# A change to a kernel

A Trainium2 kernel in raw Bass. Each change is traced through the code before it is run; then its result is given, and at the end why.

## The inputs

From the reference program:

~~~python
kernel_name = 'mk_xattn_seq_d1_seqx_r2_f32fa6'
~~~

The reference program's inputs, by name, type and shape:

~~~text
x: float32 [2, 2048, 640]
ctx_768: float32 [2, 128, 384]
L0_xattn_Wq: float32 [640, 640]
L0_xattn_Wk: float32 [384, 640]
L0_xattn_Wv: float32 [384, 640]
L0_xattn_Wq_ca: float32 [4, 640]
L0_xattn_Wk_ca: float32 [384, 640]
L0_xattn_Wv_ca: float32 [384, 640]
L0_xattn_Wout: float32 [640, 640]
L0_xattn_b_out: float32 [640]
~~~

## The kernel

This version passes the check below. Parts that the changes do not touch are left out, as marked.

~~~python
import numpy as np
import concourse.bass as bass
from concourse import mybir
from contextlib import ExitStack
F32, F32R = mybir.dt.float32, mybir.dt.float32r
ALU, ACT, AX = mybir.AluOpType, mybir.ActivationFunctionType, mybir.AxisListType
P = 128
B, S, H = 2, 2048, 640
NH, D = 8, 80
CAD = 384
NT = 4
NK = P - NT
SCALE = float(D) ** -0.5
TILES = S // P
KT = H // P
CT = CAD // P
SETS, R = 2, 4
BANK = 512
SLOTS = 32
HALF = H // 2
GROUPS = TILES // 2
G2 = 2 * P
YW = (NT - 1) * NH
YC = 2 * YW + 1
CW = 2 * NK + NH * NT
STRIDE = 1096
MMW = KT * STRIDE
PAIRS = SETS * TILES * R // 2
EW = 2 * CAD
BUFS = 3
# ... lines 31 to 37 stand in the diff
def head_pieces():
    return [[(h, max(h * D, j * P) - j * P, min((h + 1) * D, (j + 1) * P) - j * P) for h in range(NH)
             if h * D < (j + 1) * P and (h + 1) * D > j * P] for j in range(KT)]
def head_strips(pieces):
    before = [max([h * D - j * P for j in range(KT) for p in pieces[j] if p[0] == h] + [0]) for h in range(NH)]
    after = [max(P - D - (h * D - j * P) for j in range(KT) for p in pieces[j] if p[0] == h) for h in range(NH)]
    at = [before[0]]
    for h in range(1, NH):
        at.append(at[-1] + D + max(after[h - 1], before[h]))
    return at, at[-1] + D + max(after[NH - 1], 0)
def gather_pairs():
    index = np.linspace(0, CAD - 1, S).astype(np.int64)
    assert (index == (np.arange(S) * (CAD - 1)) // (S - 1)).all()
# ... lines 51 to 56 left out
def mm_at(j, k):
    if k == 0:
        return j * STRIDE, CW
    width = [3 * NK + YW * (len(y_left(a, j)) + len(y_right(a, j))) for a in range(2)]
    return j * STRIDE + CW + (width[0] if k == 2 else 0), width[k - 1]
def ps_at(j, k):
    return 0 if k == 0 else YW * (2 - len(y_left(k - 1, j)))
def s_at(j, h):
    k = 1 + h // 3 if h < 6 else 0
    at = mm_at(j, k)[0] + (YW * len(y_left(k - 1, j)) if k else 0)
# ... lines 67 to 73 stand in the diff
    ctx = ExitStack()
    with ctx:
        def sb(name, shape, dt=F32):
            return ctx.enter_context(nc.sbuf_tensor(name, shape, dt))
        def sem(name):
            return ctx.enter_context(nc.semaphore(name))
        ident = sb("ident", [P, P])
        one = sb("one", [P, 1])
        headmask = sb("headmask", [P, KT, NH])
        wca = sb("wca", [P, KT, NH, NT])
        sel = sb("sel", [P, len(pairs), P])
        with nc.sbuf_tensor("wv_in", [P, 2, CT, H], F32) as wv_in:
            pass
        wo_hi = sb("wo_hi", [P, KT, H], F32R)
        with nc.sbuf_tensor("wo_in", [P, KT, H], F32) as wo_in:
            pass
        wo_lo = sb("wo_lo", [P, KT, H], F32R)
# ... lines 91 to 97 stand in the diff
            pass
        mm_lo = sb("mm_lo", [P, MMW], F32R)
        raw1 = sb("raw1", [P, KT * SETS, R, P])
        xin = sb("xin", [P, 2, H])
        with nc.sbuf_tensor("kT", [P, NH, B * P], F32) as kT:
            pass
        ex = sb("ex", [P, 2, NH, P])
        gs = sb("gs", [P, 2, NH, SLOTS])
        as_ = sb("as_", [P, CT, NH, SLOTS])
        mpart = sb("mpart", [P, CT, SETS, R, TILES])
        mraw = sb("mraw", [P, CT * NH])
        caT = sb("caT", [P, CT, B, NT])
# ... lines 110 to 122 left out
        p2 = sb("p2", [P, CT, NH * NT])
        p2x = sb("p2x", [P, TILES, NH * NT])
        with (nc.sbuf_tensor("ctx_tok", [P, B, CAD], F32) as ctx_tok, nc.sbuf_tensor("ctxT", [P, CT, B, P], F32) as ctxT):
            pass
        with nc.sbuf_tensor("ns0", [P, R, CAD], F32) as ns0:
            pass
        aTm = sb("aTm", [P, R, CAD], F32R)
        with nc.sbuf_tensor("e", [P, BUFS, EW], F32) as e:
            pass
        with (nc.sbuf_tensor("xT_used", [P, H], F32), nc.sbuf_tensor("tmp", [P, YW, NH, 2], F32) as tmp,
              nc.sbuf_tensor("tmp_rest", [P, H - 2 * NH * YW + H], F32), nc.sbuf_tensor("bias", [P, H], F32) as bias):
# ... lines 134 to 136 left out
        with (nc.sbuf_tensor("wqT", [P, NH, H], F32) as wqT, nc.sbuf_tensor("wk_in", [P, 2, CT, H], F32) as wk_in,
              nc.sbuf_tensor("wq_in", [P, KT, H], F32) as wq_in, nc.sbuf_tensor("wqca_in", [NT, H], F32) as wqca_in,
              nc.sbuf_tensor("v_ca", [B * NT, H], F32) as v_ca):
            pass
        with (nc.sbuf_tensor("pT_hi", [P, NH, G2], F32R) as pT_hi, nc.sbuf_tensor("pT_lo", [P, NH, G2], F32R) as pT_lo,
              nc.sbuf_tensor("oT_hi", [P, KT, G2], F32R) as oT_hi, nc.sbuf_tensor("oT_lo", [P, KT, G2], F32R) as oT_lo,
              nc.sbuf_tensor("res", [P, 2, H], F32) as res):
# ... lines 144 to 147 left out
        PS = ctx.enter_context(nc.psum_tensor("PS", [P, 8, BANK], F32))
        def flat(first, banks=2):
            return PS[:, first:first + banks, :].rearrange("p b n -> p (b n)")
        def slot(T, k):
            return (3 * T + k) % 4
        def s_ps(T, h):
            k = 1 + h // 3 if h < 6 else 0
            at = (2 * YW + h % 3 * NK) if k else (h - 6) * NK
# ... lines 156 to 158 left out
        def y_ps(T, k):
            at = slot(T, k) * BANK
# ... lines 161 to 163 left out
        def y_to(i, k, lo):
            at = lo * (YW + 1)
            return ybuf[:, i].rearrange("p (a q) d -> p a q d", a=2)[:, :, 2 * (k - 1):2 * k, at:at + YW]
        def mm_two(half, j, h):
            at, step = s_at(j, h), s_at(j, h + 1) - s_at(j, h)
# ... lines 169 to 172 left out
        def mm_heads(half, j, k):
            at = s_at(j, (6, 0, 3)[k])
            n = 2 if k == 0 else 3
            return half[:, at:at + n * NK].rearrange("p (h k) -> p h k", h=n)
        def mm_g(half):
            return half[:, :].rearrange("p (j n) -> p j n", j=KT)[:, :, 2 * NK:CW]
        def y_runs(j):
            runs = []
            for k in range(2):
                at, w = mm_at(j, k + 1)
                if y_left(k, j):
                    runs.append((at, y_left(k, j)))
                if y_right(k, j):
                    runs.append((at + w - YW * len(y_right(k, j)), y_right(k, j)))
            return runs
        YRUNS = [(j, at, hs) for j in range(KT) for at, hs in y_runs(j)]
# ... lines 189 to 194 stand in the diff
        ident0, ident_made, mask_made, sel_made, vs_zero = sem("ident0"), sem("ident_made"), sem("mask_made"), sem("sel_made"), sem("vs_zero")
        dve_zero, ex_zero, aTs_zero = sem("dve_zero"), sem("ex_zero"), sem("aTs_zero")
        wqca_in_s, ctx_in_s, wk_in_s, wv_in_s, wout_in_s = (sem("wqca_loaded"), sem("ctx_loaded"), sem("wk_loaded"), sem("wv_loaded"),
                                                            sem("wout_loaded"))
        wq_in_s = [sem("wq_loaded0"), sem("wq_loaded1")]
        bias_in = sem("bias_loaded")
        wca_ps, wca_made, ctxT_ps, ctxT_made, caT_made = sem("wca_ps"), sem("wca_made"), sem("ctxT_ps"), sem("ctxT_made"), sem("caT_made")
        kT_ps, kT_made, wqT_ps, wqT_made = sem("kT_ps"), sem("kT_made"), sem("wqT_ps"), sem("wqT_made")
        raw_ps, raw1_made, mmh_made, mml_made, ca0_made = sem("raw_ps"), sem("raw1_made"), sem("mmh_made"), sem("mml_made"), sem("ca0_made")
        v_ps, v_made, vca_in = sem("v_ps"), sem("v_made"), sem("vca_in")
        vsh_made, vsl_made, woh_made, wo_made = sem("vsh_made"), sem("vsl_made"), sem("woh_made"), sem("wo_made")
        wd_made, wdh_made, wdl_made, mmgh_made, mmy_made = sem("wd_made"), sem("wdh_made"), sem("wdl_made"), sem("mmgh_made"), sem("mmy_made")
        x_in = [sem("x_in0"), sem("x_in1")]
        xT_ps, xTh_made, xTl_made = sem("xT_ps"), sem("xTh_made"), sem("xTl_made")
        sc_ps, neg_made, exp_made, yh_made, yl_made = sem("sc_ps"), sem("neg_made"), sem("exp_made"), sem("yh_made"), sem("yl_made")
        gsh_made, gs_made, gT_ps, gT_made = sem("gsh_made"), sem("gs_made"), sem("gT_ps"), sem("gT_made")
        rinv_made, norm_made = sem("rinv_made"), sem("norm_made")
        ex_out, ex_in = [sem("ex_out0"), sem("ex_out1")], [sem("ex_in0"), sem("ex_in1")]
        ones_made, aTm_zero, aTm_ps, aTm_made, ash_made, as_made = (sem("ones_made"), sem("aTm_zero"), sem("aTm_ps"), sem("aTm_made"),
                                                                    sem("ash_made"), sem("as_made"))
        mx_ps, mx_made, mraw_made, asm_hi, asm_made = sem("mx_ps"), sem("mx_made"), sem("mraw_made"), sem("asm_hi"), sem("asm_made")
        aT_ps, aTa_made, aTd_made = sem("aT_ps"), sem("aTa_made"), sem("aTd_made")
        sT_ps, e_made, eha_made, ehd_made, elo_made, pv_done = (sem("sT_ps"), sem("e_made"), sem("eha_made"), sem("ehd_made"),
                                                                sem("elo_made"), sem("pv_done"))
        nsa_made, nsd_made, nT_ps, rl_made, tmp_made, s2_made = (sem("nsa_made"), sem("nsd_made"), sem("nT_ps"), sem("rl_made"),
                                                                 sem("tmp_made"), sem("s2_made"))
# ... lines 221 to 226 stand in the diff
        stored = [sem("stored0"), sem("stored1")]
        block = ctx.enter_context(nc.Block())
        x_rows = x.rearrange("b s n -> (b s) n")
        out_rows = out.rearrange("b s n -> (b s) n")
        @block.sync
        def _(sp):
            def load_x(b, i):
                sp.dma_start(xin[:, i % 2, :], x_rows[b * S + i * P:b * S + (i + 1) * P, :]).then_inc(x_in[i % 2], 16)
            sp.dma_start(wqca_in[:, :], wqca).then_inc(wqca_in_s, 16)
            sp.dma_start(ctx_tok[:, :, :], ctx_in.rearrange("b t n -> t b n")).then_inc(ctx_in_s, 16)
            for w, t in ((wk, 0), (wkca, 1)):
                sp.dma_start(wk_in[:, t], w.rearrange("(c p) n -> p c n", p=P)).then_inc(wk_in_s, 16)
# ... lines 239 to 243 left out
            for w, t in ((wv, 0), (wvca, 1)):
                sp.dma_start(wv_in[:, t], w.rearrange("(c p) n -> p c n", p=P)).then_inc(wv_in_s, 16)
            sp.wait_ge(v_made, 3)
            sp.dma_start(wo_in[:, :, :], wout.rearrange("(j p) n -> p j n", p=P)).then_inc(wout_in_s, 16)
            for b in range(B):
                sp.dma_start(v_tok[NK:P, b, :], v_ca[b * NT:(b + 1) * NT, :]).then_inc(vca_in, 16)
            for b in range(B):
                for i in range(TILES):
                    T = b * TILES + i
                    if i >= 1:
                        sp.wait_ge(xT_ps, T)
# ... lines 255 to 258 left out
                    if i >= 1:
                        sp.wait_ge(norm_made, T)
                        sp.dma_start(ex_kept[b, i - 1], ex[:, (i - 1) % 2].rearrange("p h k -> p (h k)")).then_inc(ex_out[(i - 1) % 2], 16)
                sp.wait_ge(xT_ps, (b + 1) * TILES)
                load_x(b, 1)
                sp.wait_ge(norm_made, (b + 1) * TILES)
                sp.dma_start(ex_kept[b, TILES - 1], ex[:, (TILES - 1) % 2].rearrange("p h k -> p (h k)")).then_inc(ex_out[(TILES - 1) % 2], 16)
                def load_ex(i):
                    sp.dma_start(ex[:, i % 2].rearrange("p h k -> p (h k)"), ex_kept[b, i]).then_inc(ex_in[i % 2], 16)
                for u in range(2):
# ... lines 269 to 279 stand in the diff
                        sp.wait_ge(pT_ps, T + 3)
                        load_ex(i + 4)
                    sp.wait_ge(res_made, T + 1)
                    sp.dma_start(out_rows[T * P:(T + 1) * P, :], res[:, i % 2, :]).then_inc(stored[i % 2], 16)
                    if i + 2 < TILES:
                        load_x(b, i + 2)
                    elif b + 1 < B:
                        load_x(b + 1, i + 2 - TILES)
            for u in range(2):
                sp.wait_ge(stored[u], B * TILES // 2 * 16)
                sp.wait_ge(ex_out[u], B * TILES // 2 * 16)
        @block.gpsimd
        def _(pool):
            nc.gpsimd.memset(one[:, :], 1.0).then_inc(ident0, 1)
            nc.gpsimd.memset(ident[:, :], 0.0).then_inc(ident0, 1)
# ... lines 295 to 298 left out
            nc.gpsimd.affine_select(out=headmask[:, :, :], in_=headmask[:, :, :], compare_op=ALU.is_ge, fill=0.0, base=0,
                                    pattern=[[P, KT], [-D, NH]], channel_multiplier=1).then_inc(ident0, 1)
            pool.wait_ge(ident0, 4)
            nc.gpsimd.affine_select(out=headmask[:, :, :], in_=headmask[:, :, :], compare_op=ALU.is_gt, fill=0.0, base=D,
                                    pattern=[[-P, KT], [D, NH]], channel_multiplier=-1).then_inc(mask_made, 1)
            for half in (vs_hi, vs_lo):
                nc.gpsimd.memset(half[:, :].bitcast(F32), 0.0).then_inc(vs_zero, 1)
            nc.gpsimd.memset(sel[:, :, :], 1.0).then_inc(sel_made, 1)
            pool.wait_ge(sel_made, 1)
            for n, (i, c) in enumerate(pairs):
                base = (CAD - 1) * P * i - (S - 1) * P * c
                nc.gpsimd.affine_select(out=sel[:, n, :], in_=sel[:, n, :], compare_op=ALU.is_ge, fill=0.0, base=base,
                                        pattern=[[CAD - 1, P]], channel_multiplier=-(S - 1)).then_inc(sel_made, 1)
# ... lines 312 to 345 left out
            def value_strips(b):
# ... lines 347 to 349 left out
                for h in range(NH):
                    pool.wait_ge(vsh_made, b * NH + h + 1)
                    nc.gpsimd.tensor_tensor(vs_lo[:, strip_at[h]:strip_at[h] + D], v_tok[:, b, h * D:(h + 1) * D],
                                            vs_hi[:, strip_at[h]:strip_at[h] + D].bitcast(F32), ALU.subtract).then_inc(vsl_made, 1)
            def normalise(b, i):
                T = b * TILES + i
                pool.wait_ge(rinv_made, T + 1)
                nc.gpsimd.tensor_tensor(ex[:, i % 2, :, 0:NK], ex[:, i % 2, :, 0:NK],
                                        rinv[:, i % 2, :].unsqueeze(2).broadcast_to([P, NH, NK]), ALU.mult).then_inc(norm_made, 1)
# ... lines 359 to 364 left out
            nc.gpsimd.memset(ex[:, :, :, NK:P], 0.0).then_inc(ex_zero, 1)
            pool.wait_ge(vca_in, B * 16)
            nc.gpsimd.memset(aTs[:, :, :, :].bitcast(F32), 0.0).then_inc(aTs_zero, 1)
            for b in range(B):
                normalise(b, 0)
                if b:
                    pool.wait_ge(oT_ps, b * GROUPS * KT)
# ... lines 372 to 374 left out
                if b == 0:
                    pool.wait_ge(wout_in_s, 16)
                    for j in range(KT):
                        nc.gpsimd.tensor_tensor(wo_hi[:, j, :], wo_in[:, j, :], ones([P, H], 0), ALU.mult).then_inc(woh_made, 1)
                normalise(b, 2)
                if b == 0:
                    for j in range(KT):
                        pool.wait_ge(woh_made, j + 1)
# ... lines 383 to 388 stand in the diff
                    pool.wait_ge(p2x_made, 2 * b + (1 if i < EARLY else 2))
                    nc.gpsimd.tensor_tensor(ex[:, i % 2, :, NK:P], p2x[:, i, :].rearrange("p (h t) -> p h t", h=NH), ones([P, NH, NT], 1),
                                            ALU.mult).then_inc(px_made, 1)
                def add_bias(i):
# ... lines 393 to 402 stand in the diff
                        gathered(i + 4)
                    if b == 0 and i == 3:
                        g_columns(1)
                        y_columns(1)
        @block.scalar
        def _(act):
            for h in range(NH):
                act.wait_ge(wqT_ps, h + 1)
                nc.scalar.activation(wqT[0:D, h, :], flat(2 * (h % 2))[0:D, 0:H], ACT.Copy).then_inc(wqT_made, 1)
            for m in range(4 * KT):
                j, h = m // 4, 2 * (m % 4)
                act.wait_ge(raw_ps, m + 1)
                ps = PS[:, m % 8, :].rearrange("p (r b k) -> p r b k", r=2, b=B)
                nc.scalar.activation(mm_two(mm_hi, j, h), ps[:, :, 0, 0:NK], ACT.Copy).then_inc(mmh_made, 1)
                nc.scalar.activation(raw1[:, m // 2, 2 * (m % 2):2 * (m % 2) + 2, :], ps[:, :, 1, :], ACT.Copy).then_inc(raw1_made, 1)
            for b in range(B):
                def xT(i):
                    T = b * TILES + i
                    act.wait_ge(xT_ps, T + 1)
                    if i >= 2:
                        act.wait_ge(sc_ps, 3 * (T - 1))
                    nc.scalar.activation(xT_hi[:, i % 2].rearrange("p k n -> p (k n)"), flat(4)[:, 0:H], ACT.Copy).then_inc(xTh_made, 1)
                def exps(i, k):
                    T = b * TILES + i
                    act.wait_ge(neg_made, 3 * T + k + 1)
                    if k:
                        nc.scalar.activation(y_to(i, k, 0), y_ps(T, k), ACT.Copy).then_inc(yh_made, 1)
                    else:
                        act.wait_ge(gs_made, T + 1)
                        if i >= 2:
                            act.wait_ge(ex_out[i % 2], (b * GROUPS + i // 2) * 16)
# ... lines 434 to 470 left out
                def pair_exps(p):
                    N = b * PAIRS + p
                    act.wait_ge(sT_ps, N + 1)
                    if p >= BUFS:
                        act.wait_ge(elo_made, N - BUFS + 1)
                    ps = PS[:, 2 * (p % 2):2 * (p % 2) + 2, 0:CAD]
                    nc.scalar.activation(e[:, p % BUFS, :].rearrange("p (r n) -> p r n", r=2), ps, ACT.Exp, scale=SCALE).then_inc(e_made, 1)
                    if p % 2 == 0:
                        if p >= BUFS:
                            act.wait_ge(pv_done, N - BUFS + 1)
                        nc.scalar.activation(e_hi[:, p % BUFS, :].rearrange("p (r n) -> p r n", r=2), ps, ACT.Exp, scale=SCALE)\
                            .then_inc(eha_made, 1)
                def take(s, r):
                    act.wait_ge(pv_done, b * PAIRS + (s + 1) * PAIRS // 2 - 1 + r // 2)
                    nc.scalar.activation(ns_of(s)[0:YC, r, :], PS[0:YC, 4 + r, 0:CAD], ACT.Copy).then_inc(nsa_made, 1)
                for p in range(PAIRS):
                    pair_exps(p)
                    if p == PAIRS // 2:
# ... lines 489 to 509 stand in the diff
                    nc.scalar.activation(e2[:, g0:g1, :], e2[:, g0:g1, :], ACT.Exp, scale=-1.0).then_inc(e2_made, 1)
                def next_high(n):
# ... lines 512 to 525 stand in the diff
                        for n in range(2 * g, min(2 * g + 2, 3 * KT)):
                            next_high(n)
        @block.vector
        def _(dve):
            nc.vector.memset(gs[:, :, :, :], 0.0).then_inc(dve_zero, 1)
            nc.vector.memset(as_[:, :, :, :], 0.0).then_inc(dve_zero, 1)
            nc.vector.memset(s2[:, :, :], 0.0).then_inc(dve_zero, 1)
            dve.wait_ge(wca_ps, 1)
            dve.wait_ge(mask_made, 1)
            for j in range(KT):
                last = nc.vector.tensor_tensor(wca[:, j], PS[:, 0, j * NT:(j + 1) * NT].unsqueeze(1).broadcast_to([P, NH, NT]),
                                               headmask[:, j, :].unsqueeze(2).broadcast_to([P, NH, NT]), ALU.mult)
            last.then_inc(wca_made, 1)
            dve.wait_ge(ctxT_ps, 1)
            nc.vector.tensor_copy(ctxT[:, :, :, :].rearrange("p c b n -> p (c b n)"), flat(4)[:, 0:B * CAD]).then_inc(ctxT_made, 1)
            dve.wait_ge(ctxT_made, 1)
            nc.vector.tensor_copy(caT[:, :, :, :], ctxT[:, :, :, NK:P]).then_inc(caT_made, 1)
            for h in range(NH):
                dve.wait_ge(kT_ps, h + 1)
                nc.vector.tensor_scalar(kT[0:D, h, :], PS[0:D, 4 + h % 4, 0:B * P], -SCALE, None, ALU.mult).then_inc(kT_made, 1)
            dve.wait_ge(dve_zero, 3)
            nc.vector.memset(gs[:, :, :, 16:18], 1.0).then_inc(ones_made, 1)
            for m in range(4 * KT):
                j, h = m // 4, 2 * (m % 4)
                ps = PS[:, m % 8, :].rearrange("p (r b k) -> p r b k", r=2, b=B)
# ... lines 551 to 553 left out
                nc.vector.tensor_copy(ca0[:, 2 * m:2 * m + 2, :], ps[:, :, 0, NK:P]).then_inc(ca0_made, 1)
            for b in range(B):
# ... lines 556 to 560 left out
                def least(i, k):
# ... lines 562 to 564 left out
                    at = 2 * YW if k else 0
# ... lines 566 to 656 left out
                for r in range(R):
                    nc.vector.tensor_copy(aTs[r * SLOTS:r * SLOTS + 18, 1, r, :], PS[r * SLOTS:r * SLOTS + 18, 5, 0:CAD]).then_inc(aTd_made, 1)
                inv(TILES - 1)
                def take(s, r):
                    dve.wait_ge(pv_done, b * PAIRS + (s + 1) * PAIRS // 2 - 1 + r // 2)
                    nc.vector.tensor_copy(ns_of(s)[0:YC, r, :], PS[0:YC, 4 + r, 0:CAD]).then_inc(nsd_made, 1)
                for p in range(PAIRS):
                    N = b * PAIRS + p
                    if p % 2:
                        dve.wait_ge(e_made, N + 1)
                        if p >= BUFS:
                            dve.wait_ge(pv_done, N - BUFS + 1)
                        nc.vector.tensor_copy(e_hi[:, p % BUFS, :], e[:, p % BUFS, :]).then_inc(ehd_made, 1)
                        dve.wait_ge(ehd_made, b * PAIRS // 2 + p // 2 + 1)
                    else:
                        dve.wait_ge(eha_made, b * PAIRS // 2 + p // 2 + 1)
                        if p >= BUFS:
                            dve.wait_ge(pv_done, N - BUFS + 1)
                    nc.vector.tensor_tensor(e_lo[:, p % BUFS, :], e[:, p % BUFS, :], e_hi[:, p % BUFS, :].bitcast(F32), ALU.subtract)\
                        .then_inc(elo_made, 1)
                    if p == PAIRS // 2:
                        take(0, 1)
                        take(0, 3)
# ... lines 680 to 686 stand in the diff
                    for half in range(2):
                        last = nc.vector.tensor_tensor(tmp[:, :, :, half].rearrange("p d h -> p h d"), ps[:, :, half * (YW + 1):half * (YW + 1) + YW],
                                                       rl[:, c, :].unsqueeze(2).broadcast_to([P, NH, YW]), ALU.mult)
                    last.then_inc(tmp_made, 1)
                    dve.wait_ge(tmp_made, CT * b + c + 1)
                    nc.vector.tensor_reduce(s2[:, c * NH:(c + 1) * NH, 1:NT],
                                            tmp[:, :, :, :].rearrange("p (q t) h a -> p q t (h a)", t=NT - 1), AX.X, ALU.add).then_inc(s2_made, 1)
                def soft2(n):
                    g0, g1 = ((0, NH), (NH, CT * NH))[n]
                    dve.wait_ge(s2_made, CT * b + (1, CT)[n])
                    nc.vector.tensor_reduce(m2[:, g0:g1], s2[:, g0:g1, :], AX.X, ALU.min).then_inc(m2_made, 1)
                    dve.wait_ge(m2_made, 2 * b + n + 1)
                    nc.vector.tensor_tensor(e2[:, g0:g1, :], s2[:, g0:g1, :], m2[:, g0:g1].unsqueeze(2).broadcast_to([P, g1 - g0, NT]), ALU.subtract)\
                        .then_inc(s2d_made, 1)
                def probs2(n):
                    g0, g1 = ((0, NH), (NH, CT * NH))[n]
                    dve.wait_ge(e2_made, 2 * b + n + 1)
                    nc.vector.tensor_reduce(l2[:, g0:g1], e2[:, g0:g1, :], AX.X, ALU.add).then_inc(l2_made, 1)
                    dve.wait_ge(l2_made, 2 * b + n + 1)
                    nc.vector.reciprocal(r2[:, g0:g1], l2[:, g0:g1]).then_inc(r2_made, 1)
# ... lines 707 to 725 stand in the diff
                    dve.wait_ge(out_ps, T + 1)
# ... lines 727 to 762 stand in the diff
            pe.wait_ge(wqca_in_s, 16)
            pe.wait_ge(ident_made, 1)
            for j in range(KT):
                last = nc.tensor.transpose(PS[:, 0, j * NT:(j + 1) * NT], wqca_in[:, j * P:(j + 1) * P], ident[0:NT, 0:NT])
            last.then_inc(wca_ps, 1)
            pe.wait_ge(ctx_in_s, 16)
            for c in range(CT):
                for b in range(B):
                    last = nc.tensor.transpose(flat(4)[:, (c * B + b) * P:(c * B + b + 1) * P], ctx_tok[:, b, c * P:(c + 1) * P],
                                               ident[:, :])
# ... lines 773 to 775 left out
            for h in range(NH):
                if h >= 4:
                    pe.wait_ge(kT_made, h - 3)
                ps = PS[0:D, 4 + h % 4, 0:B * P].rearrange("p (b n) -> p b n", b=B)
# ... lines 780 to 786 left out
                if h % R == 0:
                    pe.wait_ge(wq_in_s[h // R], 16)
# ... lines 789 to 806 left out
            for b in range(B):
# ... lines 808 to 838 left out
                def step(i):
                    T = b * TILES + i
                    at = 0
# ... lines 842 to 912 left out
                def sT(p):
# ... lines 914 to 920 left out
                    elif p % 2 == 0:
                        pe.wait_ge(eha_made, b * PAIRS // 2 + p // 2)
                    else:
                        pe.wait_ge(e_made, N - 1)
                    for r in range(2):
                        if kt == 0 and s == 0:
                            pe.wait_ge(aTa_made, b * R + 2 * q + r + 1)
                        if kt == 0 and s == 1:
                            pe.wait_ge(aTd_made, b * R + 2 * q + r + 1)
# ... lines 930 to 932 left out
                def pv(p):
                    N = b * PAIRS + p
                    s, kt, q = p // (2 * TILES), p // 2 % TILES, p % 2
                    if p == 0:
                        pe.wait_ge(aTd_made, (b + 1) * R)
# ... lines 938 to 941 left out
                    if q:
                        pe.wait_ge(ehd_made, b * PAIRS // 2 + p // 2 + 1)
                    else:
                        pe.wait_ge(eha_made, b * PAIRS // 2 + p // 2 + 1)
                    for r in range(2):
                        y = ybuf[:, kt, s * R + 2 * q + r, :]
                        mul(PS[0:YC, 4 + 2 * q + r, 0:CAD], y, e_hi[:, p % BUFS, r * CAD:(r + 1) * CAD], start=(kt == 0), stop=(kt == TILES - 1), skip_group_check=True)
                    pe.wait_ge(elo_made, N + 1)
                    for r in range(2):
                        y = ybuf[:, kt, s * R + 2 * q + r, :]
# ... lines 952 to 989 stand in the diff
                                           start=(n == 0 and k == 0), stop=(n == 2 and k + 1 == len(pieces[j])))
                        last.then_inc(oT_ps, 1)
# ... lines 992 to 1005 stand in the diff
                    pe.wait_ge(x_in[0], (b + 1) * TILES * 16 + 16)
                    pe.wait_ge(pTl_made, (b + 1) * TILES)
# ... lines 1008 to 1034 stand in the diff
                    output(g, 1)
_INS = ['x', 'ctx_768', 'L0_xattn_Wq', 'L0_xattn_Wk', 'L0_xattn_Wv', 'L0_xattn_Wq_ca', 'L0_xattn_Wk_ca', 'L0_xattn_Wv_ca',
        'L0_xattn_Wout', 'L0_xattn_b_out']
def kernel(**inputs):
    import concourse.bacc as bacc
    from concourse.bass_utils import run_bass_kernel_spmd as run
# ... lines 1041 to 1050 left out
~~~

## The check

Each version is built for the chip and then run in the instruction-level simulator with its race detector on. The run must end, and the outputs must be finite and agree with the reference within bounds. A version can fail by a data race, a semaphore race, a deadlock, NaN or inf, wrong values, a read of memory that it has not written, or a refusal by the build. The simulator fills memory that was never written with NaN and refuses most reads of bytes that still belong to an earlier tile. The race detector takes semaphore waits and drains, with what follows from them, as order. Queue order serves between TensorE's matmuls and transposes, except in the row-tile case below; on another engine it does not order a compute instruction's write after an earlier compute instruction's read, whatever the distance. It also counts as data races, when nothing orders them, two engines on one PSUM bank and 32-partition quadrant, reads included; two matmuls from different row tiles of one tiling mode into one bank and quadrant; and two Pool instructions in which different Q7 cores both read or both write the same 16 partitions, the cores being counted from each operand's start partition. A wait on an engine's compute instruction covers its earlier compute instructions. Most reads of SBUF or PSUM bytes last written under another tensor's name are refused, padding included.

## Change 1, to the kernel above

~~~diff
--- before.py
+++ after.py
@@ -31,7 +31,8 @@
 UNITS = 2 * CT
 UNITS_B = TILES * UNITS
 V_BANK = (6, 2, 6)
-EARLY = 2
+OWN = 2
+EARLY = 5
 HERE = 3
 LEFT = ({0: (0, 1), 1: (1,)}, {1: (2, 3), 2: (3,)})
 RIGHT = ({2: (4,), 3: (4, 5)}, {3: (6,), 4: (6, 7)})
@@ -67,7 +68,8 @@
     return at + (h % 3 if k else h - 6) * NK
 def build(nc, x, ctx_in, wq, wk, wv, wqca, wkca, wvca, wout, bout, out):
     pairs = gather_pairs()
-    early = [n for n, (i, c) in enumerate(pairs) if i < EARLY]
+    assert pairs[:EARLY] == [(i, 0) for i in range(EARLY)]
+    early = [n for n, (i, c) in enumerate(pairs) if OWN <= i < EARLY]
     late = [n for n, (i, c) in enumerate(pairs) if i >= EARLY]
     pieces = head_pieces()
     strip_at, strip_w = head_strips(pieces)
@@ -91,7 +93,8 @@
         v_tok = sb("v_tok", [P, B, H])
         vs_hi = sb("vs_hi", [P, strip_w], F32R)
         vs_lo = sb("vs_lo", [P, strip_w], F32R)
-        with (nc.sbuf_tensor("e_hi", [P, BUFS, EW], F32R) as e_hi, nc.sbuf_tensor("ns1", [P, R, CAD], F32) as ns1):
+        with (nc.sbuf_tensor("e_hi", [P, BUFS, EW], F32R) as e_hi, nc.sbuf_tensor("ns1", [P, R, CAD], F32) as ns1,
+              nc.sbuf_tensor("vcab", [NH * NT, H], F32) as vcab, nc.sbuf_tensor("p2T", [NH * NT, G2], F32) as p2T):
             pass
         mm_hi = sb("mm_hi", [P, MMW], F32R)
         with nc.sbuf_tensor("e_lo", [P, BUFS, EW], F32R) as e_lo:
@@ -189,6 +192,14 @@
         def strip(half, j, h):
             at = strip_at[h] - (h * D - j * P)
             return half[:, at:at + P]
+        def pT_ps_of(i):
+            return flat((0, 2)[i]) if i < OWN else flat(4)
+        def pT_rows(i):
+            return NK if i < OWN else P
+        def oT_bank(g, j):
+            return (4, 0, 1, 6, 7)[j] if g == 0 else 6 + j % 2
+        def out_bank(i):
+            return 2 * (1 - i) if i < OWN else 2 * (i % 2)
         def ns_of(s):
             return (ns0, ns1)[s]
         ex_kept = nc.dram_tensor("ex_kept", (B, TILES, P, NH * P), F32, kind="Internal").ap()
@@ -221,6 +232,7 @@
         m2_made, s2d_made, e2_made, l2_made, r2_made, p2_made = (sem("m2_made"), sem("s2d_made"), sem("e2_made"), sem("l2_made"),
                                                                  sem("r2_made"), sem("p2_made"))
         p2x_ps, p2x_made, px_made = sem("p2x_ps"), sem("p2x_made"), sem("px_made")
+        vcab_zero, vcab_in, p2T_ps, p2T_made = sem("vcab_zero"), sem("vcab_in"), sem("p2T_ps"), sem("p2T_made")
         pT_ps, pTh_made, pTl_made = sem("pT_ps"), sem("pTh_made"), sem("pTl_made")
         oT_ps, oTh_made, oTl_made = sem("oT_ps"), sem("oTh_made"), sem("oTl_made")
         out_ps, xbias, res_made = sem("out_ps"), sem("xbias"), sem("res_made")
@@ -269,11 +281,16 @@
                     sp.wait_ge(ex_out[u], (b + 1) * TILES // 2 * 16)
                 for u in range(2):
                     load_ex(u)
+                sp.wait_ge(vca_in, B * 16)
+                sp.wait_ge(vcab_zero, b + 1)
+                for h in range(NH):
+                    sp.dma_start(vcab[h * NT:(h + 1) * NT, h * D:(h + 1) * D], v_tok[NK:P, b, h * D:(h + 1) * D]).then_inc(vcab_in, 16)
+                sp.wait_ge(pT_ps, b * TILES + 1)
+                load_ex(2)
                 sp.wait_ge(pv_done, (b + 1) * PAIRS)
                 sp.dma_start(bias[:, :], bout.partition_broadcast(P)).then_inc(bias_in, 16)
-                for i in range(2):
-                    sp.wait_ge(pT_ps, b * TILES + i + 1)
-                    load_ex(i + 2)
+                sp.wait_ge(pT_ps, b * TILES + 2)
+                load_ex(3)
                 for i in range(TILES):
                     T = b * TILES + i
                     if i + 4 < TILES:
@@ -383,6 +400,8 @@
                         nc.gpsimd.tensor_tensor(wo_lo[:, j, :], wo_in[:, j, :], wo_hi[:, j, :].bitcast(F32), ALU.subtract).then_inc(wo_made, 1)
                 for i in range(3, TILES):
                     normalise(b, i)
+                pool.wait_ge(sc_ps, 3 * (b + 1) * TILES)
+                nc.gpsimd.memset(vcab[:, :], 0.0).then_inc(vcab_zero, 1)
                 def gathered(i):
                     T = b * TILES + i
                     pool.wait_ge(ex_in[i % 2], (b * GROUPS + i // 2 + 1) * 16)
@@ -393,10 +412,10 @@
                     T = b * TILES + i
                     pool.wait_ge(x_in[i % 2], (b * TILES + GROUPS + i // 2 + 1) * 16)
                     nc.gpsimd.tensor_tensor(xin[:, i % 2, :], xin[:, i % 2, :], bias[:, :], ALU.add).then_inc(xbias, 1)
-                for i in range(4):
+                for i in range(OWN, 4):
                     gathered(i)
                 pool.wait_ge(bias_in, (b + 1) * 16)
-                pool.wait_ge(oT_ps, b * GROUPS * KT + 2)
+                pool.wait_ge(oT_ps, (b * GROUPS + 1) * KT)
                 for i in range(TILES):
                     add_bias(i)
                     if i + 4 < TILES:
@@ -489,21 +508,31 @@
                         take(0, 0)
                     if p == PAIRS // 2 + 1:
                         take(0, 2)
-                take(1, 0)
-                take(1, 2)
                 def pT(i):
-                    T = b * TILES + i
+                    T, n = b * TILES + i, pT_rows(i)
                     act.wait_ge(pT_ps, T + 1)
                     if i >= 2:
                         act.wait_ge(oT_ps, (b * GROUPS + i // 2) * KT)
-                    nc.scalar.activation(pT_hi[:, :, i % 2 * P:(i % 2 + 1) * P], flat(6 if i == 1 else 4).rearrange("p (h n) -> p h n", h=NH),
+                    nc.scalar.activation(pT_hi[0:n, :, i % 2 * P:(i % 2 + 1) * P], pT_ps_of(i)[0:n].rearrange("p (h n) -> p h n", h=NH),
                                          ACT.Copy).then_inc(pTh_made, 1)
+                def take_p2T():
+                    act.wait_ge(p2T_ps, b + 1)
+                    nc.scalar.activation(p2T[:, :], PS[0:NH * NT, 5, 0:G2], ACT.Copy).then_inc(p2T_made, 1)
+                def take_p2x(n):
+                    i0, i1, bank, at = ((OWN, EARLY, 5, G2), (EARLY, TILES, 7, 0))[n]
+                    act.wait_ge(p2x_ps, 2 * b + n + 1)
+                    nc.scalar.activation(p2x[:, i0:i1].rearrange("p i n -> p (i n)"), PS[:, bank, at:at + (i1 - i0) * 32], ACT.Copy)\
+                        .then_inc(p2x_made, 1)
+                pT(0)
+                take(1, 0)
+                take(1, 2)
+                pT(1)
                 def oT(g):
                     if g:
                         act.wait_ge(out_ps, b * TILES + 2 * g)
                     for j in range(KT):
                         act.wait_ge(oT_ps, (b * GROUPS + g) * KT + j + 1)
-                        nc.scalar.activation(oT_hi[:, j, :], PS[:, 6 + j % 2, 0:G2], ACT.Copy).then_inc(oTh_made, 1)
+                        nc.scalar.activation(oT_hi[:, j, :], PS[:, oT_bank(g, j), 0:G2], ACT.Copy).then_inc(oTh_made, 1)
                 def soft2(n):
                     act.wait_ge(s2d_made, 2 * b + n + 1)
                     g0, g1 = ((0, NH), (NH, CT * NH))[n]
@@ -512,14 +541,17 @@
                     j, k = n // 3, n % 3
                     nc.scalar.activation(mm_heads(mm_hi, j, k), raw_heads(j, k), ACT.Copy).then_inc(mmh_made, 1)
                 soft2(0)
-                pT(0)
-                pT(1)
-                soft2(1)
+                take_p2T()
+                take_p2x(0)
                 for g in range(GROUPS):
                     oT(g)
                     if g + 1 < GROUPS:
                         pT(2 * g + 2)
+                        if g == 1:
+                            take_p2x(1)
                         pT(2 * g + 3)
+                    if g == 0:
+                        soft2(1)
                     if b + 1 < B:
                         if g == 0:
                             act.wait_ge(nT_ps, CT * (b + 1))
@@ -680,7 +712,7 @@
                 take(1, 1)
                 take(1, 3)
                 def heads_sum(c):
-                    ps = PS[:, c, 0:NH * 50].rearrange("p (h d) -> p h d", h=NH)
+                    ps = PS[:, 5 + c, 0:NH * 50].rearrange("p (h d) -> p h d", h=NH)
                     dve.wait_ge(nT_ps, CT * b + c + 1)
                     nc.vector.reciprocal(rl[:, c, :], ps[:, :, YW]).then_inc(rl_made, 1)
                     dve.wait_ge(rl_made, CT * b + c + 1)
@@ -707,19 +739,15 @@
                     dve.wait_ge(r2_made, 2 * b + n + 1)
                     nc.vector.tensor_tensor(p2[:, :, :].rearrange("p c (h t) -> p (c h) t", t=NT)[:, g0:g1, :], e2[:, g0:g1, :],
                                             r2[:, g0:g1].unsqueeze(2).broadcast_to([P, g1 - g0, NT]), ALU.mult).then_inc(p2_made, 1)
-                def take_p2x(n):
-                    i0, i1 = ((0, EARLY), (EARLY, TILES))[n]
-                    dve.wait_ge(p2x_ps, 2 * b + n + 1)
-                    nc.vector.tensor_copy(p2x[:, i0:i1].rearrange("p i n -> p (i n)"), PS[:, 3, 0:(i1 - i0) * 32]).then_inc(p2x_made, 1)
                 def pT(i):
-                    T = b * TILES + i
+                    T, n = b * TILES + i, pT_rows(i)
                     dve.wait_ge(pTh_made, T + 1)
-                    nc.vector.tensor_tensor(pT_lo[:, :, i % 2 * P:(i % 2 + 1) * P], flat(6 if i == 1 else 4).rearrange("p (h n) -> p h n", h=NH),
-                                            pT_hi[:, :, i % 2 * P:(i % 2 + 1) * P].bitcast(F32), ALU.subtract).then_inc(pTl_made, 1)
+                    nc.vector.tensor_tensor(pT_lo[0:n, :, i % 2 * P:(i % 2 + 1) * P], pT_ps_of(i)[0:n].rearrange("p (h n) -> p h n", h=NH),
+                                            pT_hi[0:n, :, i % 2 * P:(i % 2 + 1) * P].bitcast(F32), ALU.subtract).then_inc(pTl_made, 1)
                 def oT(g):
                     for j in range(KT):
                         dve.wait_ge(oTh_made, (b * GROUPS + g) * KT + j + 1)
-                        nc.vector.tensor_tensor(oT_lo[:, j, :], PS[:, 6 + j % 2, 0:G2], oT_hi[:, j, :].bitcast(F32), ALU.subtract)\
+                        nc.vector.tensor_tensor(oT_lo[:, j, :], PS[:, oT_bank(g, j), 0:G2], oT_hi[:, j, :].bitcast(F32), ALU.subtract)\
                             .then_inc(oTl_made, 1)
                 def add_x(i):
                     T, u = b * TILES + i, i % 2
@@ -727,36 +755,36 @@
                     dve.wait_ge(xbias, T + 1)
                     if T >= 2:
                         dve.wait_ge(stored[u], (b * GROUPS + i // 2) * 16)
-                    nc.vector.tensor_tensor(res[:, u, :].rearrange("p (f n) -> p f n", f=2), PS[:, 2 * u:2 * u + 2, 0:HALF],
+                    nc.vector.tensor_tensor(res[:, u, :].rearrange("p (f n) -> p f n", f=2), PS[:, out_bank(i):out_bank(i) + 2, 0:HALF],
                                             xin[:, u, :].rearrange("p (f n) -> p f n", f=2), ALU.add).then_inc(res_made, 1)
                 def next_low(n):
                     j, k = n // 3, n % 3
                     dve.wait_ge(mmh_made, 4 * KT + n + 1)
                     nc.vector.tensor_tensor(mm_heads(mm_lo, j, k), raw_heads(j, k), mm_heads(mm_hi, j, k).bitcast(F32), ALU.subtract)\
                         .then_inc(mml_made, 1)
+                pT(0)
                 heads_sum(0)
                 soft2(0)
                 probs2(0)
-                heads_sum(1)
-                take_p2x(0)
-                heads_sum(2)
-                soft2(1)
-                pT(0)
-                probs2(1)
                 pT(1)
                 for g_ in range(GROUPS):
                     oT(g_)
-                    if g_ == 0:
-                        take_p2x(1)
                     if g_ + 1 < GROUPS:
                         pT(2 * g_ + 2)
                     add_x(2 * g_)
+                    if g_ == 0:
+                        heads_sum(1)
                     if g_ + 1 < GROUPS:
                         pT(2 * g_ + 3)
+                    if g_ == 0:
+                        heads_sum(2)
+                        soft2(1)
                     if b + 1 < B:
                         for n in range(2 * g_, min(2 * g_ + 2, 3 * KT)):
                             next_low(n)
                     add_x(2 * g_ + 1)
+                    if g_ == 0:
+                        probs2(1)
         @block.tensor
         def _(pe):
             mul = nc.tensor.matmul
@@ -952,38 +980,74 @@
                         last = mul(PS[0:YW + 1, 4 + 2 * q + r, 0:CAD], y[:, 0:YW + 1], e_lo[:, p % BUFS, r * CAD:(r + 1) * CAD],
                                    start=False, stop=(kt == TILES - 1), skip_group_check=True)
                     last.then_inc(pv_done, 1)
+                def nT(c):
+                    for h in range(NH):
+                        last = nc.tensor.transpose(PS[:, 5 + c, h * 50:h * 50 + YC], ns_of(h // R)[0:YC, h % R, c * P:(c + 1) * P], ident[0:YC, 0:YC])
+                    last.then_inc(nT_ps, 1)
+                def gather(ns, n):
+                    i0, bank, first = ((OWN, 5, G2), (EARLY, 7, 0))[n]
+                    for m in ns:
+                        i, c = pairs[m]
+                        at = first + (i - i0) * 32
+                        last = mul(PS[:, bank, at:at + 32], sel[:, m, :], p2[:, c, :], skip_group_check=True,
+                                   start=(m == 0 or pairs[m - 1][0] != i), stop=(m + 1 == len(pairs) or pairs[m + 1][0] != i))
+                    last.then_inc(p2x_ps, 1)
+                def pT(i):
+                    T, n = b * TILES + i, pT_rows(i)
+                    if i < OWN:
+                        pe.wait_ge(ex_in[i], (b * GROUPS + 1) * 16)
+                        if i == 0:
+                            pe.wait_ge(eha_made, (b + 1) * PAIRS // 2)
+                        else:
+                            pe.wait_ge(e_made, (b + 1) * PAIRS)
+                    else:
+                        pe.wait_ge(px_made, b * (TILES - OWN) + i - OWN + 1)
+                        pe.wait_ge(pTl_made, T)
+                    for h in range(NH):
+                        last = nc.tensor.transpose(pT_ps_of(i)[0:n, h * P:(h + 1) * P], ex[:, i % 2, h, 0:n], ident[:, :])
+                    last.then_inc(pT_ps, 1)
                 sT(0)
                 sT(1)
                 for p in range(PAIRS):
                     if p + 2 < PAIRS:
                         sT(p + 2)
+                    else:
+                        pT(p + 2 - PAIRS)
                     pv(p)
                 pe.wait_ge(nsa_made, 4 * (b + 1))
                 pe.wait_ge(nsd_made, 4 * (b + 1))
-                for c in range(CT):
-                    for h in range(NH):
-                        last = nc.tensor.transpose(PS[:, c, h * 50:h * 50 + YC], ns_of(h // R)[0:YC, h % R, c * P:(c + 1) * P], ident[0:YC, 0:YC])
-                    last.then_inc(nT_ps, 1)
-                def gather(ns, n):
-                    for m in ns:
-                        i, c = pairs[m]
-                        at = (i - EARLY * n) * 32
-                        last = mul(PS[:, 3, at:at + 32], sel[:, m, :], p2[:, c, :],
-                                   start=(m == 0 or pairs[m - 1][0] != i), stop=(m + 1 == len(pairs) or pairs[m + 1][0] != i))
-                    last.then_inc(p2x_ps, 1)
-                def pT(i):
-                    T = b * TILES + i
-                    pe.wait_ge(px_made, T + 1)
-                    if i >= 2:
-                        pe.wait_ge(pTl_made, T)
-                    for h in range(NH):
-                        last = nc.tensor.transpose(flat(6 if i == 1 else 4)[:, h * P:(h + 1) * P], ex[:, i % 2, h, :], ident[:, :])
-                    last.then_inc(pT_ps, 1)
+                nT(0)
+                def own_heads():
+                    passes = ((vs_hi, pT_hi), (vs_lo, pT_hi), (vs_hi, pT_lo))
+                    for n, (vv, pp) in enumerate(passes):
+                        if n == 0:
+                            pe.wait_ge(vsl_made, (b + 1) * NH)
+                            pe.wait_ge(pTh_made, b * TILES + 2)
+                            pe.wait_ge(pTl_made, b * TILES + 1)
+                        if n == 2:
+                            pe.wait_ge(sel_made, 1 + 2 * len(pairs))
+                            pe.wait_ge(p2_made, 2 * b + 1)
+                            mul(PS[0:NH * NT, 5, 0:G2], p2[:, 0, :], sel[:, 0:OWN, :].rearrange("p i n -> p (i n)"), start=True, stop=True,
+                                skip_group_check=True).then_inc(p2T_ps, 1)
+                            gather(early, 0)
+                            pe.wait_ge(pTl_made, b * TILES + 2)
+                        for j in range(KT):
+                            for k, (h, c0, c1) in enumerate(pieces[j]):
+                                mul(PS[:, oT_bank(0, j), 0:G2], strip(vv, j, h)[0:NK], pp[0:NK, h, :], start=(n == 0 and k == 0), stop=False,
+                                    skip_group_check=True)
+                    pe.wait_ge(vcab_in, (b + 1) * NH * 16)
+                    pe.wait_ge(p2T_made, b + 1)
+                    for j in range(KT):
+                        mul(PS[:, oT_bank(0, j), 0:G2], vcab[:, j * P:(j + 1) * P], p2T[:, :], start=False, stop=True,
+                            skip_group_check=True).then_inc(oT_ps, 1)
                 def heads_T(g):
                     pe.wait_ge(pTl_made, b * TILES + 2 * g + 2)
                     for j in range(KT):
-                        if g or j >= 2:
-                            pe.wait_ge(oTl_made, (b * GROUPS + g) * KT + j - 1)
+                        pe.wait_ge(oTl_made, (b * GROUPS + g) * KT + j - 1)
+                        if g == 1 and j < 2:
+                            pe.wait_ge(tmp_made, CT * b + 2 + j)
+                        if g == 2 and j == 1:
+                            pe.wait_ge(p2x_made, 2 * b + 2)
                         for n, (vv, pp) in enumerate(((vs_hi, pT_hi), (vs_lo, pT_hi), (vs_hi, pT_lo))):
                             for k, (h, c0, c1) in enumerate(pieces[j]):
                                 last = mul(PS[:, 6 + j % 2, 0:G2], strip(vv, j, h), pp[:, h, :],
@@ -992,14 +1056,16 @@
                 def output(g, u):
                     T = b * TILES + 2 * g + u
                     if g:
-                        pe.wait_ge(res_made, T - 1)
+                        pe.wait_ge(res_made, T if g == 1 and u == 0 else T - 1)
+                    else:
+                        pe.wait_ge(oTl_made, (b * GROUPS) * KT + (1, KT)[u])
                     for j in range(KT):
                         pe.wait_ge(oTl_made, (b * GROUPS + g) * KT + j + 1)
                         if g + 1 == GROUPS and u and j + 1 == KT and b + 1 < B:
                             next_xT()
                         for n, (l, rr) in enumerate(((oT_hi, wo_hi), (oT_hi, wo_lo), (oT_lo, wo_hi))):
                             for f in range(2):
-                                last = mul(PS[:, 2 * u + f, 0:HALF], l[:, j, u * P:(u + 1) * P], rr[:, j, f * HALF:(f + 1) * HALF],
+                                last = mul(PS[:, out_bank(2 * g + u) + f, 0:HALF], l[:, j, u * P:(u + 1) * P], rr[:, j, f * HALF:(f + 1) * HALF],
                                            start=(j == 0 and n == 0), stop=(j == KT - 1 and n == 2))
                     last.then_inc(out_ps, 1)
                 def next_xT():
@@ -1008,27 +1074,23 @@
                     for j in range(KT):
                         last = nc.tensor.transpose(flat(4)[:, j * P:(j + 1) * P], xin[:, 0, j * P:(j + 1) * P], ident[:, :])
                     last.then_inc(xT_ps, 1)
-                pe.wait_ge(sel_made, 1 + 2 * len(pairs))
-                pe.wait_ge(p2_made, 2 * b + 1)
-                gather(early, 0)
-                pT(0)
-                pT(1)
-                pe.wait_ge(vsl_made, (b + 1) * NH)
-                heads_T(0)
-                pe.wait_ge(p2_made, 2 * b + 2)
-                pe.wait_ge(p2x_made, 2 * b + 1)
-                gather(late, 1)
+                own_heads()
+                pe.wait_ge(oTl_made, b * GROUPS * KT + 1)
                 pT(2)
                 pe.wait_ge(wo_made, KT)
-                pe.wait_ge(tmp_made, CT * (b + 1))
                 output(0, 0)
+                nT(1)
+                nT(2)
                 pT(3)
-                pe.wait_ge(p2x_made, 2 * b + 2)
                 output(0, 1)
                 for g in range(1, GROUPS):
                     heads_T(g)
                     if g + 1 < GROUPS:
                         pT(2 * g + 2)
+                    if g == 1:
+                        pe.wait_ge(p2_made, 2 * b + 2)
+                        pe.wait_ge(oTl_made, (b * GROUPS + g) * KT + 4)
+                        gather(late, 1)
                     output(g, 0)
                     if g + 1 < GROUPS:
                         pT(2 * g + 3)
~~~

### Trace

1. Hunks in order, no judgement.
- Constants: `OWN = 2`, `EARLY = 5`; `early` is pairs with 2 <= i < 5, plus an assert on the first five pairs.
- SBUF: `vcab` [32,640] and `p2T` [32,256] join `e_hi` and `ns1` in the block that `mm_hi` is laid over.
- Helpers: `pT_ps_of`, `pT_rows`, `oT_bank`, `out_bank`. Semaphores: `vcab_zero`, `vcab_in`, `p2T_ps`, `p2T_made`.
- SP: eight `vcab` DMAs; `load_ex(2)` and `load_ex(3)` regrouped.
- Pool: `vcab` memset; `gathered` starts at 2; the `oT_ps` wait is raised to a full group.
- ACT: new `take_p2T`; `take_p2x` moves here from DVE; `pT(0)` comes before the takes; `soft2(1)` comes later.
- DVE: `heads_sum` reads bank 5+c; order changed.
- PE: `pT(0)` and `pT(1)` inside the pair loop, `nT(c)` in bank 5+c, `own_heads`, gathers in banks 5 and 7, new waits.

2. Space. `e_hi` is 3*768*4 = 9216 B, `ns1` 6144, `vcab` 2560, `p2T` 1024: 18944 B in all. `mm_hi` is 5*1096*4 = 21920 B, so the new tensors lie inside it and nothing grows.

3. Who still uses `mm_hi` when `vcab` is zeroed? Pool waits `sc_ps >= 3*(b+1)*TILES`, all scores of the batch. SP waits `vcab_zero >= b+1` before its DMAs, and PE waits `vcab_in >= (b+1)*NH*16` = 128 for b=0. That is the full count of eight DMAs. Bytes outside the eight diagonal blocks come from the memset under the same name. Rewrites for b=1 by `next_high` follow ACT's `oT(0)`, which waits for all five `oT_ps` of `own_heads`. Pool's `g_columns(1)` follows its wait on `(b*GROUPS+1)*KT`. The overlay is ordered.

4. Arithmetic of the own path. Index s*383//2047 gives 119 at s=639, so tiles 0 to 4 need c=0 only and the assert holds. The matmul `p2[:, 0, :]` by `sel[:, 0:OWN, :]` has K=128, M=32, N=256, giving rows (h,t) and columns (i,n). `vcab` row h*4+t holds v of head h, so the product adds the four missing keys. Strips are cut to `[0:NK]`, as is `pT_hi`. The values are right.

5. `pT(0)` in banks 0,1 at p=62: `sT(62)` was read by two ACT exps, and `eha_made >= 32(b+1)` covers both. `pT(1)` in banks 2,3 at p=63 waits `e_made >= 64(b+1)`; DVE makes the odd `e_hi` from SBUF. Neither needs a later pv, so no cycle. Output of 124 rows, 8*128 columns, fills two banks. If the omitted lines lay something over `pT_hi`, they do not show it here.

6. `own_heads` first pass writes banks 4,0,1,6,7. Banks 4,6,7 were released by `nsa_made` and `nsd_made` at 4(b+1), banks 0,1 by `pTh_made` 2 and `pTl_made` 1. Held.

7. Bank 5 next. `nT(0)` writes it, and DVE's `heads_sum(0)` reads it. PE waits `p2_made >= 2b+1`, which DVE raises after that read. So the p2T matmul may enter. It writes `PS[0:32, 5, 0:256]` and carries `.then_inc(p2T_ps, 1)`.

8. What follows it on PE? The very next line is `gather(early, 0)`: three matmuls for i=2,3,4 to `PS[:, 5, 256:352]`, all 128 partitions, so quadrant 0 of bank 5 is included. Between the p2T matmul and the gather there is no wait. The next PE wait, `pTl_made, b*TILES + 2`, stands after the gather.

9. What does ACT do at that time? `take_p2T` does `act.wait_ge(p2T_ps, b + 1)` and reads `PS[0:NH * NT, 5, 0:G2]`, that is bank 5, partitions 0-31. For b=0 the value 1 comes from the p2T matmul, before any gather matmul. Could something else order the two? The previous ACT instruction is `soft2(0)`, which waits `s2d_made` from DVE, earlier than `p2_made`. The wait on `p2x_ps`, raised by the gather's last matmul, stands only in `take_p2x(0)`, after the read. In the other direction PE waits `p2T_made` only before the `vcab` matmuls, after the gather. No edge runs either way.

10. Do disjoint columns save it? The Trainium skill's PSUM page says that TensorE writing and ScalarE reading one bank and quadrant collide whatever the addresses, and that guarding is by bank and quadrant. The check counts such a pair as a race. The accesses are unordered in both batches.

11. Remaining places. `pT(2)` takes banks 4,5: `oTl_made +1` releases bank 4, and `px_made` follows Pool's `p2x_made` wait, which releases bank 5. `output(0,0)` uses banks 2,3 after `pTl_made +2`, and `output(0,1)` uses banks 0,1 after `oTl_made` KT. `output(1,0)` returns to bank 0 with `res_made >= T`, so `add_x(1)` is done.

12. `nT(1)` and `nT(2)` in banks 6,7 follow `output(0,0)`, which waited for all five `oTl_made`. `heads_T(1)` waits `tmp_made` 3b+2 and 3b+3. The late gather in bank 7 waits `oTl_made` of j=3, the last user, and `heads_T(2)` j=1 waits `p2x_made`. All closed.

13. Liveness. `gathered(5)` needs `take_p2x(1)`, which needs `probs2(1)`, which follows `add_x(1)`, whose `xbias` 2 is raised before `gathered(5)`. The px count is 14 per batch and matches `b*(TILES-OWN)`. No cycle, so the run reaches step 9's pair.

14. Weighing: one fault, unordered on every schedule: ACT's `take_p2T` read against PE's `gather(early, 0)` writes in bank 5, quadrant 0. The forecast is a PSUM bank race reported in batch 0, ahead of any comparison of values.

Verdict before the run: it fails with a data race (chance of passing: 4 in 100).

### Result

The version failed with a data race.

~~~text
PsumBankConflict: PSUM bank conflict (core 0): Activation READ(PS) and the earlier PE WRITE(PS) both use PSUM bank 5, partitions 0-31, and nothing orders them: the earlier instruction is PE instruction #1626 and engine Activation is only synchronized with PE instructions through #1623.
Prior Instruction I-6625 :  PE Matmult out=[dt.float32@PS_set+2880:[[4096, 128], [1, 32]]] in=[dt.float32@p2_set:[[96, 128], [1, 32]], dt.float32@sel_set+512:[[2304, 128], [1, 128]]] start_tensor_calc=True stop_tensor_calc=True tile_size=(128, 128) tile_position=(0, 0)  update:S[p2x_ps]++1
Current Instruction I-1463 : ACT Activation wait:S[p2T_ps]>=1 out=[dt.float32@p2T_set:[[256, 32], [1, 256]]] in=[dt.float32@PS_set+2560:[[4096, 32], [1, 256]], 0, 1, 0] func=ActivationFunctionType.Copy  update:S[p2T_made]++1
~~~

## Trying a fix

Steps 8 to 10 found it. PE #1626 is the last matmul of `gather(early, 0)`, raising `p2x_ps`; Activation I-1463 is `take_p2T`, synchronized only through #1623, the `p2T_ps` matmul. Issuing the gather first makes `p2T_ps` cover all four; bank 7's late gather is already guarded.

~~~diff
--- before.py
+++ after.py
@@ -1028,7 +1028,7 @@
                             pe.wait_ge(sel_made, 1 + 2 * len(pairs))
                             pe.wait_ge(p2_made, 2 * b + 1)
+                            gather(early, 0)
                             mul(PS[0:NH * NT, 5, 0:G2], p2[:, 0, :], sel[:, 0:OWN, :].rearrange("p i n -> p (i n)"), start=True, stop=True,
                                 skip_group_check=True).then_inc(p2T_ps, 1)
-                            gather(early, 0)
                             pe.wait_ge(pTl_made, b * TILES + 2)
                         for j in range(KT):
~~~

`take_p2T` now waits on the last of the four bank 5 matmuls, and `pT(2)` reaches that bank only through `p2x_made` and `px_made`. Columns 0:256 and 256:352 are disjoint, and every early group is one matmul, so clearing the written-bits changes no sum. Both matmul kinds already follow the same PE waits, so no cycle appears. A second fault behind left-out lines or in the 32-row `vcab` matmul remains the chief risk. Chance of passing: 83 in 100.

The patched version passed the check.

The pass confirms that issuing the gather first orders `take_p2T` behind every early bank 5 matmul, and that the 32-row `vcab` matmul and the left-out lines hide no second fault from the check. The patched version was not run on a chip. The patch cures the fault by the order of the matmuls on the PE queue alone: no wait is added, and the change's own path stays whole.

## Why change 1 failed

The rule, stated by the check and by the Trainium skill's PSUM page, goes by bank and 32-partition quadrant, so disjoint columns do not help. Before the change no other matmul wrote bank 3 from the early gather until `take_p2x(1)` had read the late one, `take_p2x` read it behind `p2x_ps`, and `gather(late, 1)` waited for `p2x_made`.

On a chip the overlap would raise `PSUM_COLLISION` and could give the read wrong data, as the skill page measures; whether the two meet in time here was not run.

The trace in hindsight. The forecast was right. Steps 7 to 10 decided it, and they hold. Recounted: 14 `px_made` per batch, 18944 B against 21920 B, and `vcab_in` 8*16 = 128 hold. The result settles that no hidden edge orders the pair. Step 3's overlay of `vcab` under `mm_hi`, with the body of `g_columns`, rests partly on left-out lines, and step 5 left the `pT_hi` overlay open; the patched version, with those lines unchanged, shows no race there.

To carry over. When a second group of matmuls is packed into free columns of a PSUM bank, check that each matmul into that bank and quadrant is ordered with another engine's read there, whichever columns the two touch. It is enough that the semaphore that releases the read is raised by that matmul or a later one, or that the matmul waits until the read is done.
